# A change to a kernel

A Trainium2 kernel in raw Bass. Each change is traced through the code before it is run; then its result is given, and at the end why.

## The inputs

The reference program's inputs, by name, type and shape:

~~~text
L0_attn_x: float32 [8, 1024, 256]
L0_attn_w_qkva: float32 [768, 256]
L0_attn_gamma: float32 [256]
L0_ffn_router_w: float32 [256, 8]
L0_ffn_w0_kernel: float32 [8, 256, 1368]
L0_ffn_w1_kernel: float32 [8, 256, 1368]
L0_ffn_wo_kernel: float32 [8, 1368, 256]
~~~

## The kernel

This version passes the check below. Parts that the changes do not touch are left out, as marked.

~~~python
from contextlib import ExitStack
import numpy as np
import concourse.bass as bass
from concourse import mybir
F32 = mybir.dt.float32
F32R = mybir.dt.float32r
BF16 = mybir.dt.bfloat16
I32 = mybir.dt.int32
ALU = mybir.AluOpType
ACT = mybir.ActivationFunctionType
AXX = mybir.AxisListType.X
P = 128
PREPARE = 6
LN_EPS = 1e-5
NORM_MIN = 1e-12
FREE_SCATTER = 2
FREE_MUL = 2
FREE_DOWN = 3
FREE_ROWS = 2
class Turn:
    def __init__(self, value):
        self.value = value
    def plus(self, n):
        return Turn(self.value + n)
    @property
    def parity(self):
        return self.value % 2
def wait(eng, sem, turn, per, more):
    if turn.value * per + more > 0:
        eng.wait_ge(sem, turn.value * per + more)
class Chain:
    def __init__(self, eng, sem, per):
        self.eng, self.sem, self.per = eng, sem, per
    def begin(self, turn, done=0):
        self.turn, self.n = turn, done
    def link(self, instruction):
        self.n += 1
        instruction.then_inc(self.sem, 1)
        wait(self.eng, self.sem, self.turn, self.per, self.n)
    def end(self):
        assert self.n == self.per, (self.n, self.per)
def lines(ap):
    return ap.rearrange("p (i q c) -> p q i c", q=4, c=4)
def build(nc, x_in, w_qkva, gamma_in, router_in, w0_in, w1_in, wo_in, out):
    G, S, D = x_in.shape
    E, _, H = w0_in.shape
    CAP = (2 * S // E + 3) // 4 * 4
    KD = D // P
    TILES = S // P
    HT = TILES // 2
    T = HT * P
    NCH = 3 * D // P
    HC = -(-H // P)
    HLAST = H - (HC - 1) * P
    ROW = D + 4
    GT1, GT2, EX1, TOK = D, D + 1, D + 2, D + 3
    ESLOTS = G * CAP
    NSLOT = E * ESLOTS
    FT = ESLOTS // T
    FJ = T // P
    BATCH = 2
    NTOK = G * S
    WCOL = 2 * KD * P + D
    STAGES = 4
    XSLOTS = 3
    XG = TILES * D
    LEAD = -(2 * FJ * ROW) % P
    AHEAD = 12
    assert (G, KD, TILES, FT, T, FJ) == (8, 2, 8, 4, 512, 4) and E * 16 <= P
    slots = nc.dram_tensor("slots", [NSLOT + 2 * S, ROW], F32, kind="Internal").ap()
    out_rows = out.rearrange("g s c -> (g s) c")
    with ExitStack() as ctx:
        def sb(name, shape, dt=F32):
            return ctx.enter_context(nc.sbuf_tensor(name, shape, dt))
        def sem(name):
            return ctx.enter_context(nc.semaphore(name))
# ... lines 77 to 81 left out
        def ahead(name):
            sb(name + "_lead", [P, P - AHEAD - 4])
            tile = sb(name, [P, 2 * KD * T + 8], F32R)[:, 4:4 + 2 * KD * T]
            sb(name + "_tail", [P, AHEAD - 4])
            return tile.rearrange("p (b k t) -> p b k t", b=2, k=KD)
# ... lines 87 to 102 left out
        before = sb("before", [P, P], BF16)
# ... lines 104 to 106 left out
        halves = sb("halves", [P, 2, 2, HT])
# ... lines 108 to 113 left out
        mv1 = sb("mv1", [P, 2, HT, 2])
        ve1 = sb("ve1", [P, 2, 2, HT])
        pw1 = sb("pw1", [P, 2, 2, HT])
        nrm = sb("nrm", [P, 2, HT])
        rec = sb("rec", [P, 2, HT])
        sc1 = sb("sc1", [P, 2, HT])
        nb1 = sb("nb1", [P, 2, HT])
# ... lines 121 to 124 left out
        nb2 = sb("nb2", [P, 2, HT])
# ... lines 126 to 142 left out
        gslot = sb("gslot", [P, 2, FJ])
        wraw = rows[:, 0].rearrange("p j c -> p (j c)")[:, 0:NCH * D].rearrange("p (c d) -> p c d", c=NCH)
        rows2 = xring[:, 2 * XG:2 * XG + ROWS2].rearrange("p (b j c) -> p b j c", b=2, j=FJ)
        ysb = xring[:, 0:2 * FJ * D].rearrange("p (b j c) -> p b j c", b=2, j=FJ)
        gel = sig
        hf = y[:, 0]
        bank = [ctx.enter_context(nc.psum_tensor(f"bank{i}", [P, 512], F32)) for i in range(8)]
# ... lines 150 to 157 left out
        x_loaded = [sem(f"x_loaded{h}") for h in range(2)]
        consts_loaded = sem("consts_loaded")
        wq_loaded = sem("wq_loaded")
        consts_made = sem("consts_made")
        fill_made = sem("fill_made")
        emptied = sem("emptied")
        prefilled = [sem(f"prefilled{i}") for i in range(2)]
        wq_t = sem("wq_t")
        wq_hi = sem("wq_hi")
        wq_lo = sem("wq_lo")
        consts_raw = sem("consts_raw")
        stats_chain1 = sem("stats_chain1")
        fac_chain1 = sem("fac_chain1")
        stats_chain2 = sem("stats_chain2")
        choose_chain = sem("choose_chain")
        place_chain = sem("place_chain")
        gate_chain = sem("gate_chain")
        stats1 = sem("stats1")
        pow1 = sem("pow1")
        fac1 = sem("fac1")
        norm1 = sem("norm1")
        t1 = sem("t1")
        split_hi = sem("split_hi")
# ... lines 181 to 226 left out
        def xslot(g, h, j, n=1):
            at = (g.value % XSLOTS) * XG + (h * HT + j) * D
            return xring[:, bass.ds(at, n * D)]
        def pipeline(eng, stage_fn):
            for i in range(-2, G + 2):
                stage_fn(Turn(i))
        def live(i, ahead):
            return 0 <= i.value + ahead < G
        def experts(eng, fn):
            for e in range(E):
                fn(e, e == E - 1)
        def weight_loads(sync, e, hc):
            n = P if hc < HC - 1 else HLAST
            c = slice(hc * P, hc * P + n)
            s = hc % STAGES
            for k, w in enumerate((w0_in, w1_in)):
                src = w[bass.ds(e, 1), :, c].rearrange("o (k p) h -> p (o k) h", p=P)
                dst = stage[:, s, k * KD * P:(k + 1) * KD * P].rearrange("p (k h) -> p k h", k=KD)[:, :, 0:n]
                sync.dma_start(dst, src).then_inc(w_staged[s], 16)
            sync.dma_start(stage[0:n, s, 2 * KD * P:WCOL],
                           wo_in[bass.ds(e, 1), c, :].rearrange("o h m -> h (o m)")).then_inc(w_staged[s], 16)
        per_stage = [len(range(s, HC, STAGES)) for s in range(STAGES)]
        first_chunks = {-1: range(0, 2), 0: range(2, 6), 1: range(6, HC)}
        def staged(eng, e, hc):
            s = hc % STAGES
            eng.wait_ge(w_staged[s], 48 * per_stage[s] * e + 48 * (hc // STAGES + 1))
        def chunk_before(hc):
            return hc - STAGES if hc >= STAGES else max(c for c in range(HC) if c % STAGES == hc) - HC
        @block.sync
        def _(sync):
            def ring_half(g, h):
                at = (g.value % XSLOTS) * XG + h * HT * D
                return xring[:, bass.ds(at, HT * D)].rearrange("p (j c) -> p j c", j=HT)
            def load_x(g, h):
                if g.value >= XSLOTS:
                    wait(sync, x1_stored[h], g, 16, -16 * (XSLOTS - 1))
                    wait(sync, norm2, g, 2, -2 * XSLOTS + h + 1)
                wait(sync, x_loaded[h], g, 16, 0)
                sync.dma_start(
                    ring_half(g, h),
                    x_in[bass.ds(g.value, 1), h * T:(h + 1) * T, :].rearrange("o (j p) c -> p (o j) c", p=P),
                ).then_inc(x_loaded[h], 16)
            def store_x1(g, h):
                wait(sync, x1_done, g, 2, h + 1)
                wait(sync, x1_stored[h], g, 16, 0)
                sync.dma_start(
                    out[bass.ds(g.value, 1), h * T:(h + 1) * T, :].rearrange("o (j p) c -> p (o j) c", p=P),
                    ring_half(g, h),
                ).then_inc(x1_stored[h], 16)
            def first_weights(a, b):
                for hc in range(a, b):
                    sync.wait_ge(w_split0, chunk_before(hc) + 1)
                    weight_loads(sync, 0, hc)
            def empty_slots(t, batches):
                tile_slots = slots[0:NSLOT, :].rearrange("(e t p j) c -> e t p j c", e=E, t=FT, j=FJ)
                for q in batches:
                    wait(sync, prefilled[q % 2], t, 16 * E // 2, 16 * BATCH * (q // 2))
                    for e in range(q * BATCH, (q + 1) * BATCH):
                        sync.dma_start(tile_slots[e, bass.ds(t.value, 1)].rearrange("o p j c -> p (o j) c"),
                                       fill[:, t.value // 2, :, :]).then_inc(prefilled[q % 2], 16)
            def slots_are_empty(t):
                for filled in prefilled:
                    wait(sync, filled, t, 16 * E // 2, 16 * E // 2)
                sync.sem_inc(emptied, 2)
            load_x(Turn(0), 0)
            load_x(Turn(0), 1)
            sync.dma_start(gamma[:, :], gamma_in.rearrange("(k p) -> p k", p=P),
                           allow_slow_non_contiguous=True).then_inc(consts_loaded, 16)
            sync.dma_start(router[:, :, :], router_in.rearrange("(k p) e -> p k e", p=P)).then_inc(consts_loaded, 16)
            sync.dma_start(wraw, w_qkva.rearrange("(c p) d -> p c d", p=P)).then_inc(wq_loaded, 16)
            load_x(Turn(1), 0)
            load_x(Turn(1), 1)
            for hc in range(STAGES):
                weight_loads(sync, 0, hc)
            sync.wait_ge(fill_made, 1)
            load_x(Turn(2), 0)
            load_x(Turn(2), 1)
            batches = range(E // BATCH)
            empty_slots(Turn(0), batches)
            first_weights(STAGES, STAGES + 2)
            empty_slots(Turn(1), batches[0:2])
            first_weights(STAGES + 2, 2 * STAGES)
            empty_slots(Turn(1), batches[2:4])
            def step(i):
                for h in range(2):
                    if i.value < G + 1:
                        store_x1(i.plus(-1), h)
                    if i.value + 2 < G:
                        load_x(i.plus(2), h)
            slots_are_empty(Turn(0))
            step(Turn(1))
            first_weights(2 * STAGES, HC)
            for m in range(1, FT - 1):
                step(Turn(m * 2))
                slots_are_empty(Turn(m))
                empty_slots(Turn(m + 1), batches[0:2])
                step(Turn(m * 2 + 1))
                empty_slots(Turn(m + 1), batches[2:4])
            slots_are_empty(Turn(FT - 1))
            for i in range(G - 2, G + 1):
                step(Turn(i))
            def load_rows(e, t):
                sync.wait_ge(rows_free, FT * e + t + 1)
                for h in range(2):
                    sync.wait_ge(scatter_done[h], 2 * (t + 1) + FREE_SCATTER)
                src = slots[0:NSLOT, :].rearrange("(e s) c -> e s c", e=E)[bass.ds(e, 1), t * T:(t + 1) * T, :]
                sync.dma_start(rows2[:, t % 2], src.rearrange("o (p j) c -> p (o j) c", p=P)).then_inc(
                    rows_loaded[t % 2], 16)
# ... lines 335 to 340 left out
            def expert(e, last):
                for t in range(FT):
                    if t < FT - 1:
                        load_rows(e, t + 1)
                    elif not last:
                        load_rows(e + 1, 0)
                        for hc in range(HC):
                            sync.wait_ge(w_split, HC * e + HC + chunk_before(hc) + 1)
                            weight_loads(sync, e + 1, hc)
            experts(sync, expert)
        @block.gpsimd
        def _(pool):
            for h in range(2):
                pool.sem_inc(scatter_done[h], FREE_SCATTER)
            pool.sem_inc(rows_free, FREE_ROWS)
            pool.memset(ident[:, :], 0.0).then_inc(consts_raw, 1)
            pool.memset(before[:, :], 1.0).then_inc(consts_raw, 1)
            pool.wait_ge(consts_raw, 2)
            pool.affine_select(out=ident[:, :], in_=ident[:, :], compare_op=ALU.not_equal, fill=1.0, base=0,
                               pattern=[[-1, P]], channel_multiplier=1)
            pool.affine_select(out=before[:, :], in_=before[:, :], compare_op=ALU.is_gt, fill=0.0, base=0,
                               pattern=[[1, P]], channel_multiplier=-1)
            pool.memset(halves[:, :, 0, :], -0.5)
            pool.memset(halves[:, :, 1, :], 0.5)
            pool.memset(ones[:, :], 1.0)
            pool.memset(fill[:, :, :, 0:TOK], 0.0)
            pool.iota(fill[:, 0, :, TOK].bitcast(I32), pattern=[[1, FJ]], base=NTOK - T, channel_multiplier=FJ)
            pool.iota(fill[:, 1, :, TOK].bitcast(I32), pattern=[[1, FJ]], base=0,
                      channel_multiplier=FJ).then_inc(fill_made, 1)
            pool.iota(rank[:, :], pattern=[[-1, E]], base=E, channel_multiplier=0,
                      allow_small_or_imprecise_dtypes=True)
            pool.iota(dump[:, :], pattern=[[P, 2 * TILES]], base=NSLOT, channel_multiplier=1,
                      allow_small_or_imprecise_dtypes=True)
            pool.iota(tokid[:, :], pattern=[[P, TILES]], base=0, channel_multiplier=1,
                      allow_small_or_imprecise_dtypes=True)
            pool.memset(slotbase[:, :], float(E * ESLOTS))
            pool.memset(expert_no[:, :], 0.0).then_inc(consts_made, 1)
            def first_weights(hc):
                pool.wait_ge(w_hi0, hc + 1)
                pool.tensor_tensor(wlo[:, hc, :], stage[:, hc % STAGES, :], whi[:, hc, :].bitcast(F32),
                                   ALU.subtract).then_inc(w_split0, 1)
            def powers1(g):
                wait(pool, stats1, g, 1, 1)
                flat = [a[:, :, :, :].rearrange("p h k j -> p (h k j)") for a in (pw1, ve1, halves)]
                pool.tensor_tensor(flat[0], flat[1], flat[2], ALU.pow).then_inc(pow1, 1)
            def powers2(g, h):
                wait(pool, stats2, g, 2, h + 1)
                pool.tensor_tensor(sc2[:, h, :], ve2[:, h, :], halves[:, 0, 0, :], ALU.pow).then_inc(pow2, 1)
            def scatter(g, a, b):
                if a == 0:
                    wait(pool, emptied, g, 1, 2 - g.parity)
                    wait(pool, norm2, g, 2, 2)
                    wait(pool, routed, g, 1, 1)
                for t in range(a, b):
                    for k in range(2):
                        pool.indirect_dma_start(slots[:, :],
                                                bass.IndirectOffsetOnAxis(sloti[:, g.parity, k, t:t + 1], 0),
                                                rows[:, g.parity, t, :], None).then_inc(scattered[t // HT], 16)
            def end_scatter(g, h):
                wait(pool, scattered[h], g, 16 * 2 * HT, 16 * 2 * HT)
                pool.sem_inc(scatter_done[h], 1)
            def step(i):
                S, B, Dg = (live(i, n) for n in (2, 0, -2))
                first = first_chunks.get(i.value, ())
                before_last = i.value == G - 1
                for hc in first[0:len(first) // 2]:
                    first_weights(hc)
                if Dg:
                    scatter(i.plus(-2), 0, HT)
                if S:
                    powers1(i.plus(2))
                if before_last:
                    powers2(i, 0)
                if Dg:
                    scatter(i.plus(-2), HT, HT + 1)
                if B and not before_last:
                    powers2(i, 0)
                if Dg:
                    end_scatter(i.plus(-2), 0)
                    scatter(i.plus(-2), HT + 1, TILES)
                if B:
                    powers2(i, 1)
                for hc in first[len(first) // 2:]:
                    first_weights(hc)
                if Dg:
                    end_scatter(i.plus(-2), 1)
# ... lines 427 to 429 left out
            def expert(e, last):
                for t in range(FT):
                    for j in range(FJ):
                        pool.wait_ge(y_read, FT * FJ * e + FJ * t + j + 1 + FJ)
                        idx = rows2[:, t % 2, j, TOK:TOK + 1].bitcast(I32)
                        pool.indirect_dma_start(out_rows, bass.IndirectOffsetOnAxis(idx, 0),
                                                ysb[:, t % 2, j, :], None, compute_op=ALU.add).then_inc(added, 16)
                    pool.wait_ge(added, 16 * FJ * FT * e + 16 * FJ * (t + 1))
                    pool.sem_inc(rows_free, 1)
            experts(pool, expert)
        @block.scalar
        def _(act):
            act.sem_inc(y_read, FJ)
            act.wait_ge(consts_loaded, 32)
            def sigmoid(g, h, ch):
                wait(act, a_done, g, 4, 2 * h + ch + 1)
                act.activation(sig[:, ch, :], pa[:, :], ACT.Sigmoid).then_inc(sig_done, 1)
            def normalise1(g, h):
                wait(act, fac1, g, 1, 1)
                wait(act, t1, g, 2, h)
                for j in range(HT):
                    last = act.activation(xn[:, j, :], xslot(g, h, j), ACT.Identity,
                                          bias=nb1[:, h, j:j + 1], scale=sc1[:, h, j:j + 1])
                last.then_inc(norm1, 1)
            def split1(g, h):
                wait(act, t1, g, 2, h + 1)
                for k in range(KD):
                    act.activation(xThi[:, h, k, :], tA[k][:, :], ACT.Copy, scale=gamma[:, k:k + 1]).then_inc(split_hi, 1)
            def normalise2(g, h):
                wait(act, fac2, g, 2, h + 1)
                wait(act, t2, g, 2, h - 1)
                wait(act, scatter_done[h], g, 1, FREE_SCATTER - 1)
                for j in range(HT):
                    last = act.activation(rows[:, g.parity, h * HT + j, 0:D], xslot(g, h, j), ACT.Identity,
                                          bias=nb2[:, h, j:j + 1], scale=sc2[:, h, j:j + 1])
                last.then_inc(norm2, 1)
            def read_t2(g, h):
                wait(act, t2, g, 2, h + 1)
                wait(act, logits, g, 2, h)
                for k in range(KD):
                    act.activation(x2nT[:, k, :], tC[k][:, :], ACT.Copy).then_inc(x2nT_done, 1)
            def exponent(g):
                wait(act, shifted, g, 1, 1)
                act.activation(ex[:, :, :], dl[:, :, :], ACT.Exp).then_inc(exps, 1)
            def projection_weights():
                act.wait_ge(wq_t, 1)
                for k in range(KD):
                    for a, b in ((0, 512), (512, NCH * P)):
                        act.activation(wThi[:, k, a:b], bank[2 + 2 * k + a // 512][:, 0:b - a],
                                       ACT.Copy).then_inc(wq_hi, 1)
            def first_weights(hc):
                staged(act, 0, hc)
                act.activation(whi[:, hc, :], stage[:, hc % STAGES, :], ACT.Copy).then_inc(w_hi0, 1)
            def prepare(e, t):
                for k in range(KD):
                    act.wait_ge(ft, KD * FT * e + KD * t + k + 1)
                    act.activation(xThi[:, t % 2, k, :], tA[k][:, :], ACT.Copy).then_inc(fx_hi, 1)
            def step(i):
                A, B, C, Dg = live(i, 1), live(i, 0), live(i, -1), live(i, -2)
                if i.value == G + 1:
                    prepare(0, 0)
                first = first_chunks.get(i.value, ())
                if Dg:
                    exponent(i.plus(-2))
                if B:
                    sigmoid(i, 0, 0)
                if B:
                    sigmoid(i, 0, 1)
                if C:
                    normalise2(i.plus(-1), 0)
                if A:
                    normalise1(i.plus(1), 0)
                if i.value == -1:
                    projection_weights()
                for hc in first[0:len(first) // 2]:
                    first_weights(hc)
                if C:
                    read_t2(i.plus(-1), 0)
                if B:
                    sigmoid(i, 1, 0)
                if A:
                    split1(i.plus(1), 0)
                if C:
                    normalise2(i.plus(-1), 1)
                if B:
                    sigmoid(i, 1, 1)
                if A:
                    normalise1(i.plus(1), 1)
                if C:
                    read_t2(i.plus(-1), 1)
                for hc in first[len(first) // 2:]:
                    first_weights(hc)
                if A:
                    split1(i.plus(1), 1)
            pipeline(act, step)
            for h in range(2):
                act.wait_ge(x1_stored[h], 16 * G)
            def next_weights(e, hc):
                staged(act, e + 1, hc)
                act.wait_ge(down, HC * FT * e + HC * (FT - 1) + hc + 1 + FREE_DOWN)
                act.activation(whi[:, hc, :], stage[:, hc % STAGES, :], ACT.Copy).then_inc(w_hi, 1)
            def expert(e, last):
                for t in range(FT):
                    fetch = t == FT - 1 and not last
                    for hc in range(HC):
                        n = P if hc < HC - 1 else HLAST
                        c = HC * t + hc
                        act.wait_ge(up0, HC * FT * e + c + 1)
                        act.activation(gel[0:n, hc % 2, :], up[hc % 2][0][0:n, :],
                                       ACT.Gelu_apprx_tanh).then_inc(gelu_done, 1)
                        act.wait_ge(mul_done, HC * FT * e + c + 1 + FREE_MUL)
                        user = c - 3 if hc >= 3 else c - hc - HC + max(q for q in range(HC) if q % 3 == hc)
                        act.wait_ge(down, HC * FT * e + user + 1 + FREE_DOWN)
                        act.activation(hhi[0:n, hc % 3, :], hf[0:n, hc % 2, :], ACT.Copy).then_inc(h_hi, 1)
                        if hc == PREPARE and (t < FT - 1 or not last):
                            prepare(*(e, t + 1) if t < FT - 1 else (e + 1, 0))
                        if fetch and hc >= 3:
                            next_weights(e, hc - 3)
                    if fetch:
# ... lines 549 to 552 left out
                    for j in range(FJ):
                        if j == 0:
                            act.wait_ge(rows_done, FT * e + t + 1)
                        elif j == FJ // 2:
                            act.wait_ge(down, HC * FT * e + HC * (t + 1) + FREE_DOWN)
                        act.activation(ysb[:, t % 2, j, :], yb[j // 2][:, (j % 2) * D:(j % 2 + 1) * D], ACT.Copy,
                                       scale=gslot[:, t % 2, j:j + 1]).then_inc(y_read, 1)
            experts(act, expert)
        @block.vector
        def _(dve):
            dve.sem_inc(w_split, HC)
            dve.sem_inc(mul_done, FREE_MUL)
            dve.wait_ge(consts_loaded, 32)
            dve.wait_ge(consts_made, 1)
            in_stats1 = Chain(dve, stats_chain1, 4)
            in_fac1 = Chain(dve, fac_chain1, 4)
            in_stats2 = Chain(dve, stats_chain2, 4)
            in_choose = Chain(dve, choose_chain, 14)
            in_place = Chain(dve, place_chain, 9)
            in_gate = Chain(dve, gate_chain, FT + 1)
            def statistics1(g, h):
                wait(dve, x_loaded[h], g, 16, 16)
                in_stats1.begin(g, 2 * h)
                for j in range(HT):
                    last = dve.bn_stats(st1[:, h, j, :], xslot(g, h, j))
                in_stats1.link(last)
                for j in range(HT):
                    last = dve.bn_aggr(mv1[:, h, j, :], st1[:, h, j, :])
                in_stats1.link(last)
                if h == 1:
                    dve.tensor_scalar(ve1[:, :, 0, :], mv1[:, :, :, 1], LN_EPS, None, ALU.add)
                    dve.tensor_scalar(ve1[:, :, 1, :], mv1[:, :, :, 1], float(D), None, ALU.mult).then_inc(stats1, 1)
            def factors1(g):
                wait(dve, pow1, g, 1, 1)
                in_fac1.begin(g)
                in_fac1.link(dve.tensor_tensor(nrm[:, :, :], pw1[:, :, 0, :], pw1[:, :, 1, :], ALU.mult))
                in_fac1.link(dve.tensor_scalar(rec[:, :, :], nrm[:, :, :], NORM_MIN, None, ALU.max))
                in_fac1.link(dve.reciprocal(rec[:, :, :], rec[:, :, :]))
                in_fac1.link(dve.scalar_tensor_tensor(out=sc1[:, :, :], in0=pw1[:, :, 0, :], scalar=float(D) ** 0.5,
                                                      in1=rec[:, :, :], op0=ALU.mult, op1=ALU.mult))
                dve.scalar_tensor_tensor(out=nb1[:, :, :], in0=mv1[:, :, :, 0], scalar=-1.0, in1=sc1[:, :, :],
                                         op0=ALU.mult, op1=ALU.mult).then_inc(fac1, 1)
                in_fac1.end()
            def split1(g, h):
                for k in range(KD):
                    wait(dve, split_hi, g, 4, 2 * h + k + 1)
                    dve.scalar_tensor_tensor(out=xTlo[:, h, k, :], in0=tA[k][:, :], scalar=gamma[:, k:k + 1],
                                             in1=xThi[:, h, k, :].bitcast(F32), op0=ALU.mult,
                                             op1=ALU.subtract).then_inc(split_lo, 1)
            def recurrence(g, h, ch):
                n = 2 * h + ch + 1
                wait(dve, sig_done, g, 4, n)
                wait(dve, kv_done, g, 4, n)
                dve.tensor_tensor_scan(y[:, h, ch, :], sig[:, ch, :], pkv[:, :],
                                       0.0 if h == 0 else y[:, 0, ch, T - 1:T], ALU.mult, ALU.add).then_inc(scan_done, 1)
                wait(dve, scan_done, g, 4, n)
                wait(dve, q_done, g, 4, n)
                wait(dve, back, g, 2, h - 1)
                dve.tensor_tensor(z[:, h, ch, :], pq[:, :], y[:, h, ch, :], ALU.mult).then_inc(z_done, 1)
            def residual(g, h):
                wait(dve, back, g, 2, h + 1)
                for m in range(HT // 2):
                    at = xslot(g, h, 2 * m, 2)
                    last = dve.tensor_tensor(at, at, tC[m][:, :], ALU.add)
                last.then_inc(x1_done, 1)
            def statistics2(g, h):
                wait(dve, x1_done, g, 2, h + 1)
                in_stats2.begin(g, 2 * h)
                for j in range(HT):
                    last = dve.bn_stats(st2[:, h, j, :], xslot(g, h, j))
                in_stats2.link(last)
                for j in range(HT):
                    last = dve.bn_aggr(mv2[:, h, j, :], st2[:, h, j, :])
                in_stats2.link(last)
                dve.tensor_scalar(ve2[:, h, :], mv2[:, h, :, 1], LN_EPS, None, ALU.add).then_inc(stats2, 1)
            def factors2(g, h):
                wait(dve, pow2, g, 2, h + 1)
                dve.scalar_tensor_tensor(out=nb2[:, h, :], in0=mv2[:, h, :, 0], scalar=-1.0, in1=sc2[:, h, :],
                                         op0=ALU.mult, op1=ALU.mult).then_inc(fac2, 1)
            def over_experts(ap):
                return ap.unsqueeze(2).to_broadcast([P, TILES, E])
# ... lines 634 to 636 left out
            def shift(g):
                wait(dve, logits, g, 2, 2)
                in_choose.begin(g)
                in_choose.link(dve.reduce_max(mx[:, :], lg3, AXX))
                dve.tensor_tensor(dl[:, :, :], lg3, over_experts(mx[:, :]), ALU.subtract).then_inc(shifted, 1)
            def softmax(g):
                wait(dve, exps, g, 1, 1)
                link = in_choose.link
                link(dve.reduce_sum(sm[:, :], ex[:, :, :], AXX))
                link(dve.reciprocal(rs[:, :], sm[:, :]))
                link(dve.tensor_tensor(raw[:, :, :], ex[:, :, :], over_experts(rs[:, :]), ALU.mult))
# ... lines 648 to 664 left out
            def place(g):
                wait(dve, counted, g, 1, 1)
                in_place.begin(g)
                link = in_place.link
                link(dve.tensor_scalar(cnt1[:, :], tot, float(CAP), None, ALU.min))
                dve.tensor_tensor(pos[:, 0, :, :], cum4[:, 0], mask[:, 0, :, :], ALU.mult)
                link(dve.tensor_tensor(pos[:, 1, :, :], cum4[:, 1],
                                       cnt1[:, :].unsqueeze(1).to_broadcast([P, TILES, E]), ALU.add))
                link(dve.tensor_tensor(pos[:, 1, :, :], pos[:, 1, :, :], mask[:, 1, :, :], ALU.mult))
                link(dve.reduce_sum(psel[:, :, :].rearrange("p k t -> p (k t)"),
                                    pos[:, :, :, :].rearrange("p k t e -> p (k t) e"), AXX))
                flat = [a[:, :, :].rearrange("p k t -> p (k t)")
                        for a in (psel, gate, keep, top, slotf, sloti[:, g.parity])]
                psel2, gate2, keep2, top2, slotf2, sloti2 = flat
                row = rows[:, g.parity]
                dve.scalar_tensor_tensor(out=keep2, in0=psel2, scalar=float(CAP), in1=gate2,
                                         op0=ALU.is_lt, op1=ALU.mult)
                link(dve.scalar_tensor_tensor(out=slotf2, in0=top2, scalar=-float(ESLOTS), in1=psel2,
                                              op0=ALU.mult, op1=ALU.add))
                link(dve.scalar_tensor_tensor(out=slotf2, in0=slotf2, scalar=slotbase[:, :], in1=dump[:, :],
                                              op0=ALU.add, op1=ALU.subtract))
                link(dve.scalar_tensor_tensor(out=slotf2, in0=keep2, scalar=0.0, in1=slotf2,
                                              op0=ALU.not_equal, op1=ALU.mult))
                for h in range(2):
                    wait(dve, scatter_done[h], g, 1, FREE_SCATTER - 1)
                dve.tensor_tensor(sloti2, slotf2, dump[:, :], ALU.add)
                dve.tensor_copy(row[:, :, GT1:GT2 + 1], keep[:, :, :].rearrange("p k t -> p t k"))
                dve.tensor_scalar(row[:, :, EX1], top[:, 0, :], -1.0, float(E), ALU.mult, ALU.add)
                dve.tensor_copy(row[:, :, TOK].bitcast(I32), tokid[:, :]).then_inc(routed, 1)
                wait(dve, routed, g, 1, 1)
                link(dve.tensor_scalar(slotbase[:, :], slotbase[:, :], float(CAP), None, ALU.add))
                link(dve.tensor_scalar(tokid[:, :], tokid[:, :], float(S), None, ALU.add))
                in_place.end()
            def projection_weights():
                for k in range(KD):
                    for m, (a, b) in enumerate(((0, 512), (512, NCH * P))):
                        dve.wait_ge(wq_hi, 2 * k + m + 1)
                        dve.tensor_tensor(wTlo[:, k, a:b], bank[2 + 2 * k + m][:, 0:b - a],
                                          wThi[:, k, a:b].bitcast(F32), ALU.subtract).then_inc(wq_lo, 1)
            def prepare(e, t):
                p = t % 2
                dve.wait_ge(rows_loaded[p], 16 * FT // 2 * e + 16 * (t // 2 + 1))
                dve.scalar_tensor_tensor(out=gsel[:, 0, :], in0=rows2[:, p, :, EX1], scalar=expert_no[:, :],
                                         in1=rows2[:, p, :, GT1], op0=ALU.is_equal, op1=ALU.mult)
                in_gate.begin(Turn(e), t)
                in_gate.link(dve.scalar_tensor_tensor(out=gsel[:, 1, :], in0=rows2[:, p, :, EX1],
                                                      scalar=expert_no[:, :], in1=rows2[:, p, :, GT2],
                                                      op0=ALU.not_equal, op1=ALU.mult))
                dve.tensor_tensor(gslot[:, p, :], gsel[:, 0, :], gsel[:, 1, :], ALU.add).then_inc(gate_done, 1)
                for k in range(KD):
                    dve.wait_ge(fx_hi, KD * FT * e + KD * t + k + 1)
                    dve.tensor_tensor(xTlo[:, p, k, :], tA[k][:, :], xThi[:, p, k, :].bitcast(F32),
                                      ALU.subtract).then_inc(fx_lo, 1)
            def step(i):
                S, A, B, C, Dg = (live(i, n) for n in (2, 1, 0, -1, -2))
                if i.value == G + 1:
                    prepare(0, 0)
                if Dg:
                    shift(i.plus(-2))
                if C:
                    residual(i.plus(-1), 0)
                if B:
                    split1(i, 1)
                    recurrence(i, 0, 0)
                if C:
                    statistics2(i.plus(-1), 0)
                if Dg:
                    softmax(i.plus(-2))
                if A:
                    factors1(i.plus(1))
                if C:
                    factors2(i.plus(-1), 0)
                if B:
                    recurrence(i, 0, 1)
                if C:
                    residual(i.plus(-1), 1)
                if Dg:
                    choose(i.plus(-2), 0)
                    choose(i.plus(-2), 1)
                if C:
                    statistics2(i.plus(-1), 1)
                if B:
                    recurrence(i, 1, 0)
                if C:
                    factors2(i.plus(-1), 1)
                if A:
                    if i.value == -1:
                        projection_weights()
                    split1(i.plus(1), 0)
                if Dg:
                    place(i.plus(-2))
                if S:
                    statistics1(i.plus(2), 0)
                if B:
                    recurrence(i, 1, 1)
                if S:
                    statistics1(i.plus(2), 1)
            pipeline(dve, step)
            def next_weights(e, hc):
                dve.wait_ge(w_hi, HC * e + hc + 1)
                dve.tensor_tensor(wlo[:, hc, :], stage[:, hc % STAGES, :], whi[:, hc, :].bitcast(F32),
                                  ALU.subtract).then_inc(w_split, 1)
            def expert(e, last):
                for t in range(FT):
                    fetch = t == FT - 1 and not last
                    for hc in range(HC):
                        n = P if hc < HC - 1 else HLAST
                        c = HC * t + hc
                        dve.wait_ge(gelu_done, HC * FT * e + c + 1)
                        dve.wait_ge(up1, HC * FT * e + c + 1)
                        dve.tensor_tensor(hf[0:n, hc % 2, :], up[hc % 2][1][0:n, :], gel[0:n, hc % 2, :],
                                          ALU.mult).then_inc(mul_done, 1)
                        dve.wait_ge(h_hi, HC * FT * e + c + 1)
                        dve.tensor_tensor(hlo[0:n, hc % 3, :], hf[0:n, hc % 2, :], hhi[0:n, hc % 3, :].bitcast(F32),
                                          ALU.subtract).then_inc(h_lo, 1)
                        if hc == PREPARE and t < FT - 1:
                            prepare(e, t + 1)
                        elif hc == PREPARE and not last:
                            in_gate.begin(Turn(e), FT)
                            in_gate.link(dve.tensor_scalar(expert_no[:, :], expert_no[:, :], 1.0, None, ALU.add))
                            prepare(e + 1, 0)
                        if fetch and hc >= 3:
                            next_weights(e, hc - 3)
                    if fetch:
                        for hc in range(HC - 3, HC):
                            next_weights(e, hc)
            experts(dve, expert)
        @block.tensor
        def _(pe):
            pe.sem_inc(down, FREE_DOWN)
            pe.wait_ge(consts_made, 1)
            pe.wait_ge(consts_loaded, 32)
            PARTS = ((0, 0), (0, 1), (1, 0))
            def projection(g, h, ch):
                n = 2 * h + ch
                if ch == 0:
                    wait(pe, split_lo, g, 4, 2 * h + 2)
                for dst, which, free, done in ((pa, 2, sig_done, a_done), (pkv, 1, scan_done, kv_done),
                                               (pq, 0, z_done, q_done)):
                    wait(pe, free, g, 4, n)
                    cols = slice((which * KD + ch) * P, (which * KD + ch + 1) * P)
                    for m, (wp, xp) in enumerate(PARTS):
                        for k in range(KD):
                            last = pe.matmul(lines(dst[:, :]), (wThi, wTlo)[wp][:, k, cols],
                                             lines((xThi, xTlo)[xp][:, h, k, :]),
                                             start=m == 0 and k == 0, stop=m == 2 and k == KD - 1)
                    last.then_inc(done, 1)
            def transpose1(g, h):
                wait(pe, norm1, g, 2, h + 1)
                wait(pe, split_lo, g, 4, 2 * h)
                for j in range(HT):
                    for k in range(KD):
                        last = pe.transpose(tA[k][:, j * P:(j + 1) * P], xn[:, j, k * P:(k + 1) * P], ident[:, :])
                last.then_inc(t1, 1)
            def transpose_back(g, h):
                wait(pe, z_done, g, 4, 2 * h + 2)
                if h == 0:
                    wait(pe, x2nT_done, g, 4, 0)
                else:
                    wait(pe, x1_done, g, 2, 1)
                for j in range(HT):
                    for k in range(KD):
                        at = (j % 2) * D + k * P
                        last = pe.transpose(tC[j // 2][:, at:at + P], z[:, h, k, j * P:(j + 1) * P], ident[:, :])
                last.then_inc(back, 1)
            def transpose2(g, h):
                wait(pe, norm2, g, 2, h + 1)
                if h == 0:
                    wait(pe, x1_done, g, 2, 2)
                else:
                    wait(pe, x2nT_done, g, 4, 2)
                for j in range(HT):
                    for k in range(KD):
                        last = pe.transpose(tC[k][:, j * P:(j + 1) * P], rows[:, g.parity, h * HT + j, k * P:(k + 1) * P], ident[:, :])
                last.then_inc(t2, 1)
            def route(g, h):
                wait(pe, x2nT_done, g, 4, 2 * h + 2)
                wait(pe, shifted if h == 0 else routed, g, 1, 0)
                for j in range(HT):
                    for k in range(KD):
                        at = (h * HT + j) * E
                        last = pe.matmul(lg[:, at:at + E], x2nT[:, k, j * P:(j + 1) * P], router[:, k, :],
                                         start=k == 0, stop=k == KD - 1)
                last.then_inc(logits, 1)
            def count(g):
                wait(pe, masks, g, 1, 1)
                cum4 = cum.rearrange("p (k t e) -> p k t e", k=2, e=E)
                for t in range(TILES):
                    pe.matmul(cum4[:, :, t, :], before[:, :], mask[:, :, t, :], start=True, stop=t == 0)
                    for u in range(t):
                        pe.matmul(cum4[:, :, t, :], ones[:, :], mask[:, :, u, :], start=False, stop=u == t - 1)
                for t in range(TILES):
                    last = pe.matmul(tot, ones[:, :], mask[:, 0, t, :], start=t == 0, stop=t == TILES - 1)
                last.then_inc(counted, 1)
            pe.wait_ge(wq_loaded, 16)
            for k in range(KD):
                for c in range(NCH):
                    last = pe.transpose(bank[2 + 2 * k + c // 4][:, (c % 4) * P:(c % 4 + 1) * P],
                                        wraw[:, c, k * P:(k + 1) * P], ident[:, :])
            last.then_inc(wq_t, 1)
            def prepare(e, t):
                p = t % 2
                pe.wait_ge(rows_loaded[p], 16 * FT // 2 * e + 16 * (t // 2 + 1))
                for k in range(KD):
                    for j in range(FJ):
                        last = pe.transpose(tA[k][:, j * P:(j + 1) * P], rows2[:, p, j, k * P:(k + 1) * P], ident[:, :])
                    last.then_inc(ft, 1)
            def step(i):
                A, B, C, Dg = live(i, 1), live(i, 0), live(i, -1), live(i, -2)
                if i.value == 0:
                    pe.wait_ge(wq_lo, 2 * KD)
                if C:
                    transpose_back(i.plus(-1), 0)
                if B:
                    projection(i, 0, 0)
                if C:
                    transpose_back(i.plus(-1), 1)
                if B:
                    projection(i, 0, 1)
                if B:
                    projection(i, 1, 0)
                if C:
                    transpose2(i.plus(-1), 0)
                if A:
                    transpose1(i.plus(1), 0)
                if C:
                    route(i.plus(-1), 0)
                if Dg:
                    count(i.plus(-2))
                if B:
                    projection(i, 1, 1)
                if C:
                    transpose2(i.plus(-1), 1)
                if A:
                    transpose1(i.plus(1), 1)
                if i.value == G:
                    prepare(0, 0)
                if C:
                    route(i.plus(-1), 1)
# ... lines 904 to 939 left out
            def expert(e, last):
                for t in range(FT):
                    for hc in range(HC):
                        up_chunk(e, t, hc)
                        if hc == PREPARE and (t < FT - 1 or not last):
                            prepare(*(e, t + 1) if t < FT - 1 else (e + 1, 0))
                        if hc >= 2:
                            down_chunk(e, t, hc - 2)
                    for hc in range(HC - 2, HC):
                        down_chunk(e, t, hc)
            experts(pe, expert)
    return nc
_INS = ["L0_attn_x", "L0_attn_w_qkva", "L0_attn_gamma", "L0_ffn_router_w", "L0_ffn_w0_kernel", "L0_ffn_w1_kernel",
        "L0_ffn_wo_kernel"]
def kernel(**inputs):
# ... lines 955 to 960 left out
    for name in _INS:
        a = _np.ascontiguousarray(inputs[name])
        arrays[f"in_{name}"] = a
        args.append(nc.dram_tensor(f"in_{name}", a.shape, _mybir.dt.from_np(a.dtype), kind="ExternalInput").ap())
    out = nc.dram_tensor("out_0", arrays["in_L0_attn_x"].shape, F32, kind="ExternalOutput").ap()
# ... lines 966 to 969 left out
~~~

## The check

Each version is built for the chip and then run in the instruction-level simulator with its race detector on. The run must end, and the outputs must be finite and agree with the reference within bounds. A version can fail by a data race, a semaphore race, a deadlock, NaN or inf, wrong values, a read of memory that it has not written, or a refusal by the build. The simulator fills memory that was never written with NaN and refuses most reads of bytes that still belong to an earlier tile.

## Change 1, to the kernel above

~~~diff
--- before.py
+++ after.py
@@ -168,6 +168,7 @@
         consts_raw = sem("consts_raw")
         stats_chain1 = sem("stats_chain1")
         fac_chain1 = sem("fac_chain1")
+        first_fac_chain1 = sem("first_fac_chain1")
         stats_chain2 = sem("stats_chain2")
         choose_chain = sem("choose_chain")
         place_chain = sem("place_chain")
@@ -289,11 +290,11 @@
                     wait(sync, filled, t, 16 * E // 2, 16 * E // 2)
                 sync.sem_inc(emptied, 2)
             load_x(Turn(0), 0)
+            sync.dma_start(wraw, w_qkva.rearrange("(c p) d -> p c d", p=P)).then_inc(wq_loaded, 16)
             load_x(Turn(0), 1)
             sync.dma_start(gamma[:, :], gamma_in.rearrange("(k p) -> p k", p=P),
                            allow_slow_non_contiguous=True).then_inc(consts_loaded, 16)
             sync.dma_start(router[:, :, :], router_in.rearrange("(k p) e -> p k e", p=P)).then_inc(consts_loaded, 16)
-            sync.dma_start(wraw, w_qkva.rearrange("(c p) d -> p c d", p=P)).then_inc(wq_loaded, 16)
             load_x(Turn(1), 0)
             load_x(Turn(1), 1)
             for hc in range(STAGES):
@@ -360,7 +361,7 @@
                                pattern=[[-1, P]], channel_multiplier=1)
             pool.affine_select(out=before[:, :], in_=before[:, :], compare_op=ALU.is_gt, fill=0.0, base=0,
                                pattern=[[1, P]], channel_multiplier=-1)
-            pool.memset(halves[:, :, 0, :], -0.5)
+            pool.memset(halves[:, :, 0, :], -0.5).then_inc(consts_raw, 1)
             pool.memset(halves[:, :, 1, :], 0.5)
             pool.memset(ones[:, :], 1.0)
             pool.memset(fill[:, :, :, 0:TOK], 0.0)
@@ -379,8 +380,13 @@
                 pool.wait_ge(w_hi0, hc + 1)
                 pool.tensor_tensor(wlo[:, hc, :], stage[:, hc % STAGES, :], whi[:, hc, :].bitcast(F32),
                                    ALU.subtract).then_inc(w_split0, 1)
+            def powers1_first(h):
+                pool.wait_ge(consts_made, 1)
+                pool.wait_ge(stats1, h + 1)
+                flat = [a[:, h, :, :].rearrange("p k j -> p (k j)") for a in (pw1, ve1, halves)]
+                pool.tensor_tensor(flat[0], flat[1], flat[2], ALU.pow).then_inc(pow1, 1)
             def powers1(g):
-                wait(pool, stats1, g, 1, 1)
+                wait(pool, stats1, g, 1, 2)
                 flat = [a[:, :, :, :].rearrange("p h k j -> p (h k j)") for a in (pw1, ve1, halves)]
                 pool.tensor_tensor(flat[0], flat[1], flat[2], ALU.pow).then_inc(pow1, 1)
             def powers2(g, h):
@@ -407,8 +413,11 @@
                     first_weights(hc)
                 if Dg:
                     scatter(i.plus(-2), 0, HT)
-                if S:
+                if S and i.value > -2:
                     powers1(i.plus(2))
+                elif S:
+                    powers1_first(0)
+                    powers1_first(1)
                 if before_last:
                     powers2(i, 0)
                 if Dg:
@@ -440,12 +449,16 @@
         @block.scalar
         def _(act):
             act.sem_inc(y_read, FJ)
-            act.wait_ge(consts_loaded, 32)
+            act.wait_ge(consts_raw, 3)
+            act.activation(nb2[:, 0, 0:1], halves[:, 0, 0, 0:1], ACT.Sigmoid)
             def sigmoid(g, h, ch):
                 wait(act, a_done, g, 4, 2 * h + ch + 1)
                 act.activation(sig[:, ch, :], pa[:, :], ACT.Sigmoid).then_inc(sig_done, 1)
             def normalise1(g, h):
-                wait(act, fac1, g, 1, 1)
+                if g.value == 0:
+                    act.wait_ge(fac1, h + 1)
+                else:
+                    wait(act, fac1, g, 1, 2)
                 wait(act, t1, g, 2, h)
                 for j in range(HT):
                     last = act.activation(xn[:, j, :], xslot(g, h, j), ACT.Identity,
@@ -477,6 +490,15 @@
                     for a, b in ((0, 512), (512, NCH * P)):
                         act.activation(wThi[:, k, a:b], bank[2 + 2 * k + a // 512][:, 0:b - a],
                                        ACT.Copy).then_inc(wq_hi, 1)
+            def first_step():
+                normalise1(Turn(0), 0)
+                projection_weights()
+                act.wait_ge(consts_loaded, 32)
+                split1(Turn(0), 0)
+                normalise1(Turn(0), 1)
+                first_weights(0)
+                split1(Turn(0), 1)
+                first_weights(1)
             def first_weights(hc):
                 staged(act, 0, hc)
                 act.activation(whi[:, hc, :], stage[:, hc % STAGES, :], ACT.Copy).then_inc(w_hi0, 1)
@@ -485,6 +507,9 @@
                     act.wait_ge(ft, KD * FT * e + KD * t + k + 1)
                     act.activation(xThi[:, t % 2, k, :], tA[k][:, :], ACT.Copy).then_inc(fx_hi, 1)
             def step(i):
+                if i.value == -1:
+                    first_step()
+                    return
                 A, B, C, Dg = live(i, 1), live(i, 0), live(i, -1), live(i, -2)
                 if i.value == G + 1:
                     prepare(0, 0)
@@ -499,8 +524,6 @@
                     normalise2(i.plus(-1), 0)
                 if A:
                     normalise1(i.plus(1), 0)
-                if i.value == -1:
-                    projection_weights()
                 for hc in first[0:len(first) // 2]:
                     first_weights(hc)
                 if C:
@@ -562,10 +585,9 @@
         def _(dve):
             dve.sem_inc(w_split, HC)
             dve.sem_inc(mul_done, FREE_MUL)
-            dve.wait_ge(consts_loaded, 32)
-            dve.wait_ge(consts_made, 1)
             in_stats1 = Chain(dve, stats_chain1, 4)
             in_fac1 = Chain(dve, fac_chain1, 4)
+            in_first_fac1 = Chain(dve, first_fac_chain1, 8)
             in_stats2 = Chain(dve, stats_chain2, 4)
             in_choose = Chain(dve, choose_chain, 14)
             in_place = Chain(dve, place_chain, 9)
@@ -579,12 +601,26 @@
                 for j in range(HT):
                     last = dve.bn_aggr(mv1[:, h, j, :], st1[:, h, j, :])
                 in_stats1.link(last)
-                if h == 1:
+                if g.value == 0:
+                    dve.tensor_scalar(ve1[:, h, 0, :], mv1[:, h, :, 1], LN_EPS, None, ALU.add)
+                    dve.tensor_scalar(ve1[:, h, 1, :], mv1[:, h, :, 1], float(D), None, ALU.mult).then_inc(stats1, 1)
+                elif h == 1:
                     dve.tensor_scalar(ve1[:, :, 0, :], mv1[:, :, :, 1], LN_EPS, None, ALU.add)
                     dve.tensor_scalar(ve1[:, :, 1, :], mv1[:, :, :, 1], float(D), None, ALU.mult).then_inc(stats1, 1)
+            def factors1_first(h):
+                dve.wait_ge(pow1, h + 1)
+                in_first_fac1.begin(Turn(0), 4 * h)
+                link = in_first_fac1.link
+                link(dve.tensor_tensor(nrm[:, h, :], pw1[:, h, 0, :], pw1[:, h, 1, :], ALU.mult))
+                link(dve.tensor_scalar(rec[:, h, :], nrm[:, h, :], NORM_MIN, None, ALU.max))
+                link(dve.reciprocal(rec[:, h, :], rec[:, h, :]))
+                link(dve.scalar_tensor_tensor(out=sc1[:, h, :], in0=pw1[:, h, 0, :], scalar=float(D) ** 0.5,
+                                              in1=rec[:, h, :], op0=ALU.mult, op1=ALU.mult))
+                dve.scalar_tensor_tensor(out=nb1[:, h, :], in0=mv1[:, h, :, 0], scalar=-1.0, in1=sc1[:, h, :],
+                                         op0=ALU.mult, op1=ALU.mult).then_inc(fac1, 1)
             def factors1(g):
-                wait(dve, pow1, g, 1, 1)
-                in_fac1.begin(g)
+                wait(dve, pow1, g, 1, 2)
+                in_fac1.begin(g.plus(-1))
                 in_fac1.link(dve.tensor_tensor(nrm[:, :, :], pw1[:, :, 0, :], pw1[:, :, 1, :], ALU.mult))
                 in_fac1.link(dve.tensor_scalar(rec[:, :, :], nrm[:, :, :], NORM_MIN, None, ALU.max))
                 in_fac1.link(dve.reciprocal(rec[:, :, :], rec[:, :, :]))
@@ -715,7 +751,18 @@
                     dve.wait_ge(fx_hi, KD * FT * e + KD * t + k + 1)
                     dve.tensor_tensor(xTlo[:, p, k, :], tA[k][:, :], xThi[:, p, k, :].bitcast(F32),
                                       ALU.subtract).then_inc(fx_lo, 1)
+            def first_step():
+                factors1_first(0)
+                projection_weights()
+                dve.wait_ge(consts_loaded, 32)
+                split1(Turn(0), 0)
+                factors1_first(1)
+                dve.wait_ge(consts_made, 1)
+                statistics1(Turn(1), 0)
             def step(i):
+                if i.value == -1:
+                    first_step()
+                    return
                 S, A, B, C, Dg = (live(i, n) for n in (2, 1, 0, -1, -2))
                 if i.value == G + 1:
                     prepare(0, 0)
@@ -726,6 +773,8 @@
                 if B:
                     split1(i, 1)
                     recurrence(i, 0, 0)
+                if i.value == 0:
+                    statistics1(Turn(1), 1)
                 if C:
                     statistics2(i.plus(-1), 0)
                 if Dg:
@@ -748,8 +797,6 @@
                 if C:
                     factors2(i.plus(-1), 1)
                 if A:
-                    if i.value == -1:
-                        projection_weights()
                     split1(i.plus(1), 0)
                 if Dg:
                     place(i.plus(-2))
@@ -793,7 +840,6 @@
         def _(pe):
             pe.sem_inc(down, FREE_DOWN)
             pe.wait_ge(consts_made, 1)
-            pe.wait_ge(consts_loaded, 32)
             PARTS = ((0, 0), (0, 1), (1, 0))
             def projection(g, h, ch):
                 n = 2 * h + ch
@@ -839,6 +885,8 @@
                 last.then_inc(t2, 1)
             def route(g, h):
                 wait(pe, x2nT_done, g, 4, 2 * h + 2)
+                if (g.value, h) == (0, 0):
+                    pe.wait_ge(consts_loaded, 32)
                 wait(pe, shifted if h == 0 else routed, g, 1, 0)
                 for j in range(HT):
                     for k in range(KD):
@@ -871,12 +919,17 @@
                     last.then_inc(ft, 1)
             def step(i):
                 A, B, C, Dg = live(i, 1), live(i, 0), live(i, -1), live(i, -2)
+                if i.value == -1:
+                    transpose1(Turn(0), 0)
+                    return
                 if i.value == 0:
                     pe.wait_ge(wq_lo, 2 * KD)
                 if C:
                     transpose_back(i.plus(-1), 0)
                 if B:
                     projection(i, 0, 0)
+                if i.value == 0:
+                    transpose1(Turn(0), 1)
                 if C:
                     transpose_back(i.plus(-1), 1)
                 if B:
~~~

### Trace

1. Hunks in order.
- New semaphore `first_fac_chain1`.
- Sync: the `wraw` load moves ahead of `load_x(Turn(0), 1)`.
- Pool: the `halves[:, :, 0, :]` memset increments `consts_raw` (third count).
- Pool: `powers1_first(h)` per half; `powers1` waits `stats1 >= g+2`; step -2 calls the new form.
- Act: the `consts_loaded` wait is replaced by `consts_raw >= 3` and a Sigmoid writing `nb2[:, 0, 0:1]`.
- Act: `normalise1` waits `fac1 >= h+1` for g=0, else g+2; `first_step` replaces step -1.
- DVE: both head waits go; per-half `ve1`, `factors1_first`, `factors1` offsets, `first_step`; `statistics1(1, 1)` moves to step 0.
- PE: the `consts_loaded` wait moves into `route(0, 0)`; `transpose1(0, 1)` moves to step 0, after `projection(0, 0, 0)`.

2. Counts. `stats1`: g=0 gives 1 and 2; g=1 gives 3, and `powers1(1)` waits 1+2=3; g=7 gives 9 and waits 9. `pow1` and `fac1` run the same way: 2 after g=0, g+2 after g. `fac_chain1`: `factors1(1)` begins with turn 0 and waits 1..4; g=7 waits 25..28. `first_fac_chain1` waits 1..4, then 5..8. `stats_chain1` is still issued in the order (0,0), (0,1), (1,0), (1,1), (2,0). `w_hi0`: `first_chunks[-1]` is chunks 0 and 1, both kept in Act's `first_step`. Each count has a single incrementing engine and matches its waits.

3. The new Sigmoid. Operands are fp32 SBUF [128,1], legal on ScalarE. Is `consts_raw >= 3` met only by the right memset? Pool itself waits `consts_raw >= 2` before issuing the third increment, so 3 means `halves[:, :, 0, :]` is written. The write to `nb2[:, 0, 0:1]` meets DVE's `factors2(0, 0)` write later. That write follows DVE waits on `split_hi` and `sig_done`, which later Act instructions increment; ScalarE's queue is strict FIFO by the Trainium skill, PSUM page. The value is overwritten before `normalise2` reads it.

4. `powers1_first` reads `halves[:, h]`, both k planes. `pool.wait_ge(consts_made, 1)` covers the memsets, since `consts_made` rides the last Pool set-up instruction. The flatten `p k j -> p (k j)` covers a contiguous 2×4 block. `ve1[:, h]` is written before `stats1` reaches h+1.

5. Removed head waits. `gamma` on Act: `act.wait_ge(consts_loaded, 32)` precedes `split1(0, 0)`; same on DVE. `router` on PE: waited in `route(0, 0)`. `rank`, `dump`, `tokid`, `slotbase`, `expert_no` on DVE: `dve.wait_ge(consts_made, 1)` stands in `first_step`, ahead of step 2. `statistics1(0, h)` uses only x and immediates. Every moved read keeps a wait.

6. `ve1`, `mv1`, `pw1` reuse. `statistics1(1, 0)` overwrites `mv1[:, 0]`, last read by the final instruction of `factors1_first(0)`; chain waits of `factors1_first(1)` and its own `bn_stats` link lie between. `statistics1(1, 1)` writes all of `ve1` after DVE has waited `pow1 >= 2`. `powers1(1)` overwrites `pw1` after `stats1 >= 3`, which follows both first factors. These close.

7. `sc1`, `nb1` reuse. `factors1(1)` at DVE step 0 overwrites both halves, of which `normalise1(0, 1)` reads half 1 on Act. DVE step 0 begins with `split1(0, 1)`, waiting `split_hi >= 3, 4`, produced after `normalise1(0, 1)`. If DVE passes that wait, the read is ordered before the write.

8. PSUM `tA`. The bank map is in lines left out. `transpose1(0, 1)` waits `split_lo >= 2`, so both readers of half 0 are done. `projection(0, 0, 0)` follows `pe.wait_ge(wq_lo, 4)`, so banks 2 to 5 are drained first.

9. Progress to the end of step -1.
- DVE step -2: `stats1` = 2. Pool step -2: `pow1` = 2.
- DVE: `factors1_first(0)`, `fac1` = 1. Act: `normalise1(0, 0)`, `norm1` = 1.
- PE: weight transposes, `wq_t` = 1; `transpose1(0, 0)`, `t1` = 1.
- Act `projection_weights`: `wq_hi` = 4. DVE: `wq_lo` = 4.
- Act `split1(0, 0)`: `split_hi` = 2. DVE: `split_lo` = 2; `factors1_first(1)`, `fac1` = 2.
- Act `normalise1(0, 1)` (`fac1 >= 2`, `t1 >= 1`): `norm1` = 2; `first_weights(0)`; `split1(0, 1)` needs `t1 >= 2`.

10. Does PE reach `transpose1(0, 1)`? It first runs `projection(0, 0, 0)`, n=0. The wait `split_lo >= 2` is met. The waits `wait(pe, free, g, 4, 0)` evaluate to 0 and are skipped for all three destinations. `a_done`, `kv_done`, `q_done` become 1. `transpose1(0, 1)` then finds `norm1` = 2 and `split_lo` = 2, so `t1` = 2. Act finishes `split1(0, 1)` (`split_hi` = 4), does `first_weights(1)`, and enters step 0 with `sigmoid(0, 0, 0)`.

11. Step 0. DVE: `split1(0, 1)` gives `split_lo` = 4; `recurrence(0, 0, 0)` gives `scan_done`, `z_done` = 1; `statistics1(1, 1)` gives `stats1` = 3; `factors1(1)` needs `pow1 >= 3`. Pool step -1 runs `first_weights(0)` (`w_hi0 >= 1`, met), `powers1(1)`, then `first_weights(1)`. `pow1` = 3, `fac1` = 3. PE `projection(0, 0, 1)` needs the frees at 1, met. `projection(0, 1, 0)` needs `z_done >= 2` from `recurrence(0, 0, 1)`, which follows `factors1(1)` and needs only `sigmoid(0, 0, 1)`. Act `normalise1(1, 0)` waits `fac1 >= 3`, `t1 >= 2`. `transpose1(1, 0)` waits `norm1 >= 3`, `split_lo >= 4`. No cycle forms; `powers1(2)` in Pool step 0 waits `stats1 >= 4` from the end of DVE step 0, as `factors1(2)` falls in step 1.

12. Pool step 0 opens with `first_weights(2)` and `(3)`, needing Act step 0 chunks 2 and 3, staged by the first `weight_loads`. Later chunks need `w_split0 >= 1, 2` on Sync, which now arrive after DVE's step 0 head; Sync waits for nothing that head needs, as `load_x(1, 1)` is issued earlier.

13. `wraw` aliases `rows[:, 0]`; its load moves earlier, with its own semaphore `wq_loaded`, and no earlier user exists. The `xThi[:, 1]` write by `split1(0, 1)` touches a different half from the one `projection(0, 0, 0)` reads. `transpose1(0, 0)` sits directly behind the weight transposes, as before; `transpose1(0, 1)` now runs after the projection and after `wq_lo` = 4, a stronger order against the weight banks.

14. Weighing. Counts agree, no cycle appears, and each moved read keeps a wait. The riskiest new accesses are the Sigmoid write to `nb2`, ordered through `split_hi` and `sig_done` before `factors2(0, 0)`, and the Pool read of `halves`, closed by `pool.wait_ge(consts_made, 1)`. The forecast is a pass.

Verdict before the run: it passes the check (chance of passing: 80 in 100).

### Result

The version passed the check. It also gave the right result on a Trainium2 chip.

## Why change 1 passed

A near version failed with a data race:

~~~text
RaceCondition: Single-core race (core 0)
READ(halves) without proper synchronization with prior op WRITE(halves) which is Pool instruction #10, but this READ is only synchronized with Pool instructions through #6.
Prior Instruction I-702 :  PL Memset out=[dt.float32@halves_set:[[16, 128], [8, 2], [1, 4]]] mode=Const constant=3204448256  update:S[consts_raw]++1
Current Instruction I-714 :  PL TensorTensor wait:S[stats1]>=1 out=[dt.float32@pw1_set:[[16, 128], [1, 8]]] in=[dt.float32@ve1_set:[[16, 128], [1, 8]], dt.float32@halves_set:[[16, 128], [1, 8]]] op=AluOpType.pow  update:S[pow1]++1
~~~

From that version to this one:

~~~diff
--- before.py
+++ after.py
@@ -382,4 +382,5 @@
                                    ALU.subtract).then_inc(w_split0, 1)
             def powers1_first(h):
+                pool.wait_ge(consts_made, 1)
                 pool.wait_ge(stats1, h + 1)
                 flat = [a[:, h, :, :].rearrange("p k j -> p (k j)") for a in (pw1, ve1, halves)]
~~~

The easiest place to break was the Pool read of `halves` in `powers1_first`. In the kernel before the change, `powers1` waited only on `stats1`. DVE raised `stats1` only after its head line `dve.wait_ge(consts_made, 1)`, so the memsets of `halves` were ordered before the read by way of DVE. The change removes that head wait, and `statistics1(0, 0)` now raises `stats1` after `x_loaded` alone.

The near version shows the result. I-714, waiting only `S[stats1]>=1`, reads `halves`; I-702 is the memset that increments `consts_raw`, the `-0.5` plane. The message counts the read as synchronized through Pool instruction #6, while the write is #10. The rule comes from the message: program order on Pool does not order a read after a write, and a wait or an explicit drain is needed. The Trainium skill, GPSIMD Engine Reference, warns likewise that consecutive Pool instructions are no barrier between Q7 cores.

`pool.wait_ge(consts_made, 1)` restores the order: `consts_made` is incremented by `pool.memset(expert_no[:, :], 0.0)`, the last set-up instruction, issued after both `halves` memsets. A wait on `consts_raw >= 3` (not run) would not follow the `0.5` memset, which comes later. Whether the near version would read stale bytes on a chip is not run.

The trace in hindsight. Step 4 decided it: it tied the read of both planes of `halves` to `pool.wait_ge(consts_made, 1)`, and step 14 named that read among the riskiest. Two steps slip without touching the verdict. Step 11 says `recurrence(0, 0, 1)` needs only `sigmoid(0, 0, 1)`; it also waits `kv_done >= 2` and `q_done >= 2`, which `projection(0, 0, 1)` raises. Step 12 puts both `w_split0` counts after DVE's step 0 head; only the second must follow it, behind `powers1(1)`, while the first needs only `w_hi0 >= 1` from Act's `first_step`. Step 5 listed only DVE's own reads under the removed `consts_made` wait and missed that this wait had also ordered Pool's `powers1` through `stats1`. Steps 8 and 13 rested on the bank map in left-out lines; the pass settles for the simulator that the moved `transpose1(0, 1)` meets no data race, and that the `nb2` write of step 3 is ordered.

To carry over. When a head wait on set-up constants is removed from one engine, list the reads on other engines that were ordered only through semaphores that engine raises later. A Pool read of bytes written by an earlier Pool memset needs an explicit drain between them or a semaphore wait that is ordered after that memset, directly or through another engine.
